# A change to a kernel

A Trainium2 kernel in Tile. Each change is traced through the code before it is run; then its result is given, and at the end why.

## The inputs

From the reference program:

~~~python
kernel_name = 'mk_adaln_ffn_d1_seqx_r4_8bed85'
~~~

The reference program's inputs, by name, type and shape:

~~~text
x: float32 [64, 64, 1024]
cond_128: float32 [64, 128]
fside_S_0: float32 [64]
L0_cond_weight: float32 [64, 16, 9]
L0_cond_c_weight: float32 [64, 128]
L0_ffn_gate: float32 [8, 16]
L0_ffn_kernel: float32 [1024, 1024]
L0_ffn_bias: float32 [1024]
L0_ffn_lora_A: float32 [16, 32, 1024]
L0_ffn_lora_B: float32 [16, 1024, 32]
L0_ffn_lora_A_shared: float32 [32, 1024]
L0_ffn_lora_B_shared: float32 [1024, 32]
~~~

## The kernel

This version passes the check below.

~~~python
from contextlib import ExitStack
import concourse.bass as bass
import concourse.tile as tile
from concourse import mybir
from concourse.masks import make_identity
from concourse._compat import with_exitstack
F32 = mybir.dt.float32
F32R = mybir.dt.float32r
ALU = mybir.AluOpType
ACTF = mybir.ActivationFunctionType
PSUM = bass.MemoryType.PSUM
P = 128
NS, C, L = 64, 64, 1024
G, CG, OG, KW = 4, 16, 16, 9
D = 1024
NB, NL, R = 8, 16, 32
NT = NS // 2
BT = NT // NB
JB = 129
CH = ((0, 352), (352, 320), (672, 352))
CA = 1
DS = 3 * R
NBIAS = 2
E = mybir.EngineType
ORDERED = (E.PE, E.SP)
AW = 8 * R
@with_exitstack
def adaln_ffn(ctx: ExitStack, tc: tile.TileContext, xt, x, tw, w0, w1, w2, la, lb, gt,
              las, lbs, cw, ct, fs, bias, out):
    nc = tc.nc
    wsrc = (w0, w1, w2)
    const = ctx.enter_context(tc.tile_pool(name="const", bufs=1))
    pcv = ctx.enter_context(tc.tile_pool(name="pcv", bufs=2, space=PSUM))
    pmm = ctx.enter_context(tc.tile_pool(name="pmm", bufs=6, space=PSUM))
    raw = ctx.enter_context(tc.tile_pool(name="raw", bufs=7))
    dram = ctx.enter_context(tc.tile_pool(name="dram", bufs=2, space=bass.MemoryType.DRAM))
    work = ctx.enter_context(tc.tile_pool(name="work", bufs=2))
    def f32(t):
        return t.bitcast(F32)
    def hi_of(dst, src):
        nc.scalar.copy(dst, src)
    def lo_of(dst, src, hi, eng=None):
        (eng or nc.vector).tensor_tensor(dst, src, f32(hi), ALU.subtract)
    xin, xsp = {}, {}
    def load(i, g=0, n=G):
        if i not in xin:
            xin[i] = work.tile([P, G, 2, JB], F32, tag="xt", name=f"xt{i}", bufs=2)
        nc.sync.dma_start(xin[i][:, g:g + n], xt[i][:, g:g + n])
    def split(i, g=0, n=G, eng=None):
        if i not in xsp:
            xsp[i] = [work.tile([P, G, 2, JB], F32R, tag=t, name=f"{t}{i}", bufs=2) for t in ("xh", "xl")]
        t, (h, l) = xin[i], xsp[i]
        s = slice(g, g + n)
        hi_of(h[:, s], t[:, s])
        lo_of(l[:, s], t[:, s], h[:, s], eng)
    th = const.tile([P, 2, G, P], F32R, name="th")
    tl = const.tile([P, 2, G, P], F32R, name="tl")
    cadd = const.tile([P, G, NS], F32, name="cadd")
    cps, zs, ysp = {}, {}, {}
    def conv(i, hf):
        h, l = xsp[i]
        ps = pcv.tile([P, 2, 2, P], F32, tag="cv", name=f"cv{i}_{hf}")
        cps[i, hf] = ps
        for gg in range(2):
            g = 2 * hf + gg
            prods = [(kt, a, b) for a, b in ((th, h), (tl, h), (th, l)) for kt in range(2)]
            for n, (kt, a, b) in enumerate(prods):
                nc.tensor.matmul(ps[:, gg], a[:, kt, g, :], b[:, g, :, kt:kt + P],
                                 start=(n == 0), stop=(n == len(prods) - 1))
    def turned(i, hf, act=False):
        if hf == 0:
            zs[i] = (work.tile([P, G, 2, P], F32, tag="v", name=f"v{i}", bufs=1),
                     work.tile([P, 8, P], F32, tag="z", name=f"z{i}", bufs=1))
        v, z = zs[i]
        g0 = 2 * hf
        ps = cps.pop((i, hf))
        if act:
            for gg in range(2):
                for n in range(2):
                    m = 2 * i + n
                    nc.scalar.activation(v[:, g0 + gg, n], ps[:, gg, n], ACTF.Identity,
                                         bias=cadd[:, g0 + gg, m:m + 1])
        else:
            c = cadd[:, g0:g0 + 2, 2 * i:2 * i + 2]
            nc.vector.tensor_tensor(v[:, g0:g0 + 2], ps, c.unsqueeze(3).to_broadcast([P, 2, 2, P]), ALU.add)
        nc.vector.transpose(
            z[:, :, hf * 64:hf * 64 + 64].rearrange("p k (m o) -> p m k o", o=OG),
            v[:, g0:g0 + 2].rearrange("p g n j -> p (g n j)"))
    def halves(i, m=0, n=P):
        if i not in ysp:
            ysp[i] = [work.tile([P, 8, P], F32R, tag=t, name=f"{t}{i}", bufs=2) for t in ("yh", "yl")]
        yh, yl = ysp[i]
        z = zs[i][1][:, :, m:m + n]
        hi_of(yh[:, :, m:m + n], z)
        lo_of(yl[:, :, m:m + n], z, yh[:, :, m:m + n])
    sar = work.tile([DS, 8, P], F32, tag="xr", name="sar", bufs=2)
    sbr = work.tile([DS, D], F32, tag="xr", name="sbr", bufs=2)
    sa = work.tile([DS, 8, P], F32R, tag="ot", name="sa", bufs=2)
    sb = work.tile([DS, D], F32R, tag="ot", name="sb", bufs=2)
    def shared(dst, src, q, eng=None):
        hi_of(dst, src)
        rows = slice(q * R, q * R + R)
        lo_of(dst[rows], src[rows], dst[rows], eng)
    wh = [const.tile([P, 8, 352], F32R, name=f"wh{c}") for c in range(3)]
    wl = [const.tile([P, 8, 352], F32R, name=f"wl{c}") for c in range(3)]
    wst = {}
    def wload(c, k0, to=None):
        wr = raw.tile([P, 2, CH[c][1]], F32, tag="st", name=f"wr{c}_{k0}") if to is None else to
        nc.sync.dma_start(wr, wsrc[c][:, k0:k0 + 2, :])
        wst[c, k0] = wr
    pf = {}
    def fmm(c, k0, pool=(pcv, "cv")):
        c0, n = CH[c]
        for k in (k0, k0 + 1):
            pf[c, k] = pool[0].tile([P, n], F32, tag=pool[1], name=f"pf{c}_{k}")
            nc.tensor.matmul(pf[c, k], sa[:, k, :], sb[:, c0:c0 + n], start=True, stop=True)
    def fold(c, k0, eng=None, fill=()):
        n = CH[c][1]
        wr = wst.pop((c, k0))
        for k in (k0, k0 + 1):
            nc.vector.tensor_tensor(wr[:, k - k0, :], wr[:, k - k0, :], pf.pop((c, k)), ALU.add)
            for w, m in fill[k - k0:k - k0 + 1]:
                mix(0, w, (m,))
        h, l = wh[c][:, k0:k0 + 2, :n], wl[c][:, k0:k0 + 2, :n]
        hi_of(h, wr)
        lo_of(l, wr, h, eng)
    lora = [const.tile([P, NL, AW], F32, name="lora_a")]
    gat = const.tile([P, NL, NB], F32, name="gat")
    def lload(w, n0, n):
        nc.sync.dma_start(lora[w][:, n0:n0 + n, :], (la, lb)[w][:, n0:n0 + n, :])
    bst = [const.tile([DS + NBIAS, D], F32R, name=f"bst{n}") for n in range(2)]
    eff = {}
    def mix(b, w, ns):
        if b not in eff:
            eff[b] = work.tile([P, 2, AW], F32, tag="eff", name=f"eff{b}", bufs=2)
        e = eff[b][:, w]
        for n in ns:
            if n == 0:
                nc.vector.tensor_scalar(e, lora[w][:, 0], gat[:, 0, b:b + 1], None, ALU.mult)
            else:
                nc.vector.scalar_tensor_tensor(e, lora[w][:, n], gat[:, n, b:b + 1], e, ALU.mult, ALU.add)
    def put_a(b):
        e = eff[b][:, 0].rearrange("p (k r) -> p k r", r=R)
        h = wh[CA][:, :, 320:352]
        hi_of(h, e)
        lo_of(wl[CA][:, :, 320:352], e, h)
    def put_b(b, q=nc.gpsimd):
        t = work.tile([P, 2, AW], F32R, tag="bhl", name=f"bhl{b}", bufs=1)
        hi_of(t[:, 0], eff[b][:, 1])
        lo_of(t[:, 1], eff[b][:, 1], t[:, 0])
        sc = dram.tile([P, 2, AW], F32, tag="bsc", name=f"bsc{b}")
        q.dma_start(sc, f32(t))
        for n, part in enumerate((0, 1, 0)):
            q.dma_start(
                f32(bst[b % 2][n * R:n * R + R, :]).rearrange("r (c d) -> r c d", d=AW),
                sc[:, part].rearrange("(c r) d -> r c d", r=R))
    axt = [const.tile([DS + NBIAS, P], F32R, name=f"axt{n}") for n in range(2)]
    ident = const.tile([P, P], F32, name="ident")
    acc, axs, xrs, ots = {}, {}, {}, {}
    def residual(i):
        xrs[i] = work.tile([P, D], F32, tag="xr", name=f"xr{i}", bufs=2)
        nc.sync.dma_start(xrs[i], x[i * P:(i + 1) * P, :])
    def product(i, c, ks=range(8)):
        yh, yl = ysp[i]
        n = CH[c][1]
        m = n + R if c == CA else n
        if ks[0] == 0:
            acc[i, c] = pmm.tile([P, 352], F32, tag="mm", name=f"mm{i}_{c}")
        ps = acc[i, c]
        for k in ks:
            for q, (a, b) in enumerate(((yh, wh), (yh, wl), (yl, wh))):
                nc.tensor.matmul(ps[:, :m], a[:, k, :], b[c][:, k, :m],
                                 start=(k == 0 and q == 0), stop=(k == 7 and q == 2))
    def lora_out(i):
        axs[i] = work.tile([P, 3, R], F32, tag="axs", name=f"axs{i}")
        nc.scalar.copy(axs[i], acc[i, CA][:, 320:352].unsqueeze(1).to_broadcast([P, 3, R]))
    def turn(i):
        pt = pcv.tile([DS, P], F32, tag="cv", name=f"pt{i}")
        nc.tensor.transpose(pt, axs.pop(i).rearrange("p a r -> p (a r)"), ident)
        at = axt[i % 2]
        hi_of(at[0:DS, :], pt)
        lo_of(at[2 * R:3 * R, :], pt[2 * R:3 * R, :], at[2 * R:3 * R, :])
    def finish(i, c):
        c0, n = CH[c]
        if i not in ots:
            ots[i] = work.tile([P, D], F32, tag="ot", name=f"ot{i}", bufs=2)
        ot, ps = ots[i], acc.pop((i, c))
        nc.tensor.matmul(ps[:, :n], axt[i % 2], bst[(i // BT) % 2][:, c0:c0 + n],
                         start=False, stop=True, skip_group_check=True)
        nc.vector.tensor_tensor(ot[:, c0:c0 + n], ps[:, :n], xrs[i][:, c0:c0 + n], ALU.add)
    def store(i, c0=0, n=D):
        nc.scalar.dma_start(out[i * P:(i + 1) * P, c0:c0 + n], ots[i][:, c0:c0 + n])
    twr = work.tile([P, 2, G, P], F32, tag="v", name="twr", bufs=1)
    cwt = work.tile([P, G, P], F32, tag="eff", name="cwt", bufs=2)
    ctt = const.tile([P, NS], F32, name="ctt")
    fst = const.tile([P, G], F32, name="fst")
    bia = const.tile([P, 8], F32, name="bia")
    bih = const.tile([P, NBIAS, 8], F32R, name="bih")
    nc.gpsimd.dma_start(ctt, ct)
    nc.gpsimd.dma_start(cwt, cw)
    nc.gpsimd.dma_start(fst, fs)
    nc.gpsimd.dma_start(gat, gt)
    nc.gpsimd.dma_start(bia, bias)
    for t in axt:
        nc.gpsimd.memset(f32(t[DS:DS + NBIAS, :]), 1.0)
    make_identity(nc, ident)
    n0 = CH[0][1]
    for g in (0, 2):
        nc.sync.dma_start(twr[:, :, g:g + 2], tw[:, :, g:g + 2])
        load(0, g, 2)
    nc.sync.dma_start(sar, las)
    nc.sync.dma_start(sbr[:, :n0], lbs[:, :n0])
    wload(0, 0)
    load(1)
    wload(0, 2)
    wload(0, 4)
    wload(0, 6)
    nc.sync.dma_start(sbr[:, n0:], lbs[:, n0:])
    for k0 in range(0, 8, 2):
        wload(2, k0)
    lload(0, 0, 8)
    lload(0, 8, 8)
    for k0 in range(0, 4, 2):
        wload(1, k0)
    load(2)
    lora.append(const.tile([P, NL, AW], F32, name="lora_b"))
    lload(1, 0, 8)
    for k0 in range(4, 8, 2):
        wload(1, k0)
    lload(1, 8, 8)
    load(3)
    pool, early = nc.gpsimd, (pmm, "mm")
    for g in (0, 2):
        s = (slice(None), slice(None), slice(g, g + 2))
        hi_of(th[s], twr[s])
        lo_of(tl[s], twr[s], th[s])
        split(0, g, 2)
    shared(sa, sar, 2)
    shared(sb[:, :n0], sbr[:, :n0], 1, pool)
    hi_of(bih[:, 0, :], bia)
    lo_of(bih[:, 1, :], bia, bih[:, 0, :])
    for t in bst:
        for n in range(NBIAS):
            nc.gpsimd.dma_start(f32(t[DS + n:DS + n + 1, :]).rearrange("o (p d) -> o p d", p=P), f32(bih[:, n, :]))
    conv(0, 0)
    pc = pmm.tile([P, G, NS], F32, tag="mm", name="pc")
    for g in range(G):
        nc.tensor.matmul(pc[:, g, :], cwt[:, g, :], ctt, start=True, stop=True)
    nc.vector.tensor_tensor(cadd, pc, fst.unsqueeze(2).to_broadcast([P, G, NS]), ALU.add)
    conv(0, 1)
    fmm(0, 0, early)
    fmm(0, 2, early)
    split(1, eng=pool)
    turned(0, 0, True)
    fold(0, 0, pool)
    turned(0, 1, True)
    conv(1, 0)
    fmm(0, 4, early)
    halves(0, 0, 64)
    halves(0, 64, 64)
    fold(0, 2)
    fold(0, 4, pool)
    conv(1, 1)
    fmm(0, 6, early)
    turned(1, 0, True)
    fold(0, 6)
    shared(sb[:, n0:], sbr[:, n0:], 1)
    turned(1, 1, True)
    product(0, 0, range(0, 2))
    fmm(2, 0, early)
    product(0, 0, range(2, 5))
    fmm(2, 2, early)
    product(0, 0, range(5, 8))
    halves(1)
    fold(2, 0, pool)
    fmm(2, 4)
    fold(2, 2, pool)
    product(1, 0, range(0, 3))
    fold(2, 4, pool, ((0, 0), (0, 1)))
    fmm(2, 6)
    product(1, 0, range(3, 6))
    fold(2, 6, None, ((0, 2), (0, 3)))
    fmm(1, 0)
    product(1, 0, range(6, 8))
    fold(1, 0, pool, ((0, 4), (0, 5)))
    product(0, 2, range(0, 3))
    fmm(1, 2)
    fold(1, 2, pool, ((0, 6), (0, 7)))
    product(0, 2, range(3, 6))
    mix(0, 0, range(8, 9))
    fmm(1, 4)
    product(0, 2, range(6, 8))
    split(2)
    fold(1, 4, pool, ((0, 9), (0, 10)))
    mix(0, 0, range(11, 12))
    product(1, 2, range(0, 2))
    fmm(1, 6)
    fold(1, 6, None, ((0, 12), (0, 13)))
    mix(0, 0, range(14, 16))
    put_a(0)
    product(1, 2, range(2, 8))
    conv(2, 0)
    conv(2, 1)
    mix(0, 1, range(0, 16))
    put_b(0, nc.sync)
    product(0, 1)
    turned(2, 0, True)
    turned(2, 1, True)
    lora_out(0)
    halves(2)
    split(3)
    residual(0)
    residual(1)
    product(1, 1)
    lora_out(1)
    turn(0)
    turn(1)
    for i in range(2, NT):
        b, q = divmod(i, BT)
        fill = []
        if b + 1 < NB and q < BT - 1:
            for n in range(NL * q // (BT - 1) if b else 0, NL * (q + 1) // (BT - 1)):
                fill += [(0, n), (1, n)]
        def filler(n):
            for w, m in fill[:n]:
                mix(b + 1, w, (m,))
            del fill[:n]
        if i + 2 < NT:
            load(i + 2)
        residual(i)
        if i + 1 < NT:
            conv(i + 1, 0)
            conv(i + 1, 1)
        if i == 2:
            for j in range(2):
                for c in (0, 2, 1):
                    finish(j, c)
            store(0)
        store(i - 1)
        if i + 1 < NT:
            turned(i + 1, 0)
            turned(i + 1, 1)
            filler(3)
            halves(i + 1)
        if i + 2 < NT:
            split(i + 2, eng=pool)
        filler(2)
        product(i, 1)
        lora_out(i)
        product(i, 0, range(0, 4))
        turn(i)
        product(i, 0, range(4, 8))
        finish(i, 1)
        finish(i, 0)
        if b + 1 < NB and q == BT - 1:
            put_a(b + 1)
        filler(len(fill))
        if b + 1 < NB and q == BT - 2:
            put_b(b + 1)
        product(i, 2)
        finish(i, 2)
    store(NT - 1)
    last = {}
    nosync = mybir.DependencyInfo(mybir.DependencyClass.NoSync, mybir.DependencyReason.DATA)
    for ins in list(nc.cur_bb.bb.instructions):
        if ins.engine in ORDERED:
            if ins.engine in last:
                tc.add_manual_dep(ins, last[ins.engine].name, nosync, reason="issue order")
            last[ins.engine] = ins
def kernel(x, cond_128, fside_S_0, L0_cond_weight, L0_cond_c_weight, L0_ffn_gate, L0_ffn_kernel,
           L0_ffn_bias, L0_ffn_lora_A, L0_ffn_lora_B, L0_ffn_lora_A_shared, L0_ffn_lora_B_shared):
    import numpy as np
    import concourse.bacc as bacc
    from concourse.bass_utils import run_bass_kernel_spmd
    f = np.float32
    x, cond, fside, w, c_w, gate, kern, bias, lo_a, lo_b, sh_a, sh_b = (
        np.asarray(a) for a in (
            x, cond_128, fside_S_0, L0_cond_weight, L0_cond_c_weight, L0_ffn_gate, L0_ffn_kernel,
            L0_ffn_bias, L0_ffn_lora_A, L0_ffn_lora_B, L0_ffn_lora_A_shared, L0_ffn_lora_B_shared))
    xp = np.zeros((NS, C, 8 * JB), f)
    xp[:, :, 4:4 + L] = x
    xt = xp.reshape(NT, 2, G, CG, JB, 8).transpose(0, 5, 3, 2, 1, 4).reshape(NT, P, G, 2, JB)
    tw = np.zeros((8, CG, 2, G, 8, OG), f)
    wg = w.reshape(G, OG, CG, KW)
    for kt in range(2):
        for ti in range(8):
            for to in range(8):
                k = 8 * kt + ti - to
                if 0 <= k < KW:
                    tw[ti, :, kt, :, to, :] = wg[:, :, :, k].transpose(2, 0, 1)
    tw = tw.reshape(P, 2, G, P)
    wk = kern.reshape(4, 32, 4, 2, D).transpose(2, 1, 0, 3, 4).reshape(P, 8, D)
    ws = [wk[:, :, c0:c0 + n] for c0, n in CH]
    la = lo_a.reshape(NL, R, 4, 32, 4, 2).transpose(4, 3, 0, 2, 5, 1).reshape(P, NL, AW)
    lb = lo_b.reshape(NL, 4, AW, R).transpose(1, 3, 0, 2).reshape(P, NL, AW)
    gt = np.broadcast_to(gate.T.reshape(1, NL, NB), (P, NL, NB))
    las = sh_a.reshape(R, 4, 32, 4, 2).transpose(0, 1, 4, 3, 2).reshape(R, D)
    las = np.concatenate([las] * 3)
    lbs = np.concatenate([sh_b.T] * 3)
    cw = np.broadcast_to(c_w.T.reshape(P, G, 1, OG), (P, G, 8, OG)).reshape(P, G, P)
    fs = np.broadcast_to(fside.reshape(G, 1, OG), (G, 8, OG)).reshape(G, P).T
    xr = x.reshape(NT, 2, G, OG, L).transpose(0, 2, 1, 3, 4).reshape(NS * C, L)
    given = [xt, xr, tw, *ws, la, lb, gt, las, lbs, cw, cond.T, fs, bias.reshape(P, 8)]
    nc = bacc.Bacc("TRN2", target_bir_lowering=False, num_devices=1)
    arrays, args = {}, []
    for n, a in enumerate(given):
        a = np.ascontiguousarray(a)
        arrays[f"in_{n}_dram"] = a
        args.append(nc.dram_tensor(f"in_{n}_dram", a.shape, mybir.dt.from_np(a.dtype), kind="ExternalInput").ap())
    args.append(nc.dram_tensor("out_0_dram", (NS * C, D), F32, kind="ExternalOutput").ap())
    with tile.TileContext(nc) as tc:
        adaln_ffn(tc, *args)
    r = run_bass_kernel_spmd(nc, [arrays], core_ids=[0])
    return np.ascontiguousarray(
        r.results[0]["out_0_dram"].reshape(NT, G, 2, OG, L).transpose(0, 2, 1, 3, 4)).reshape(NS, C, L)
~~~

## The check

Each version is built for the chip and then run in the instruction-level simulator with its race detector on. The run must end, and the outputs must be finite and agree with the reference within bounds. A version can fail by a data race, a semaphore race, a deadlock, NaN or inf, wrong values, a read of memory that it has not written, or a refusal by the build. The simulator fills memory that was never written with NaN and refuses most reads of bytes that still belong to an earlier tile. Tile gives a tile its slot at its first write; tiles of one tag take their slots in the order in which the code first writes them, while other ready work may be reordered; a deadlock over slots is found when the kernel is built.

## Change 1, to the kernel above

~~~diff
--- before.py
+++ after.py
@@ -22,7 +22,7 @@
 DS = 3 * R
 NBIAS = 2
 E = mybir.EngineType
-ORDERED = (E.PE, E.SP)
+ORDERED = (E.PE, E.DVE, E.SP, E.Activation, E.Pool)
 AW = 8 * R
 @with_exitstack
 def adaln_ffn(ctx: ExitStack, tc: tile.TileContext, xt, x, tw, w0, w1, w2, la, lb, gt,
@@ -67,7 +67,7 @@
             for n, (kt, a, b) in enumerate(prods):
                 nc.tensor.matmul(ps[:, gg], a[:, kt, g, :], b[:, g, :, kt:kt + P],
                                  start=(n == 0), stop=(n == len(prods) - 1))
-    def turned(i, hf, act=False):
+    def evac(i, hf, act=False):
         if hf == 0:
             zs[i] = (work.tile([P, G, 2, P], F32, tag="v", name=f"v{i}", bufs=1),
                      work.tile([P, 8, P], F32, tag="z", name=f"z{i}", bufs=1))
@@ -83,16 +83,23 @@
         else:
             c = cadd[:, g0:g0 + 2, 2 * i:2 * i + 2]
             nc.vector.tensor_tensor(v[:, g0:g0 + 2], ps, c.unsqueeze(3).to_broadcast([P, 2, 2, P]), ALU.add)
+    def turned(i, hf, act=None):
+        if act is not None:
+            evac(i, hf, act)
+        v, z = zs[i]
+        g0 = 2 * hf
         nc.vector.transpose(
             z[:, :, hf * 64:hf * 64 + 64].rearrange("p k (m o) -> p m k o", o=OG),
             v[:, g0:g0 + 2].rearrange("p g n j -> p (g n j)"))
-    def halves(i, m=0, n=P):
+    def halves(i, m=0, n=P, hi=True, lo=True):
         if i not in ysp:
             ysp[i] = [work.tile([P, 8, P], F32R, tag=t, name=f"{t}{i}", bufs=2) for t in ("yh", "yl")]
         yh, yl = ysp[i]
         z = zs[i][1][:, :, m:m + n]
-        hi_of(yh[:, :, m:m + n], z)
-        lo_of(yl[:, :, m:m + n], z, yh[:, :, m:m + n])
+        if hi:
+            hi_of(yh[:, :, m:m + n], z)
+        if lo:
+            lo_of(yl[:, :, m:m + n], z, yh[:, :, m:m + n])
     sar = work.tile([DS, 8, P], F32, tag="xr", name="sar", bufs=2)
     sbr = work.tile([DS, D], F32, tag="xr", name="sbr", bufs=2)
     sa = work.tile([DS, 8, P], F32R, tag="ot", name="sa", bufs=2)
@@ -114,16 +121,16 @@
         for k in (k0, k0 + 1):
             pf[c, k] = pool[0].tile([P, n], F32, tag=pool[1], name=f"pf{c}_{k}")
             nc.tensor.matmul(pf[c, k], sa[:, k, :], sb[:, c0:c0 + n], start=True, stop=True)
-    def fold(c, k0, eng=None, fill=()):
-        n = CH[c][1]
-        wr = wst.pop((c, k0))
+    def fadd(c, k0, fill=()):
+        wr = wst[c, k0]
         for k in (k0, k0 + 1):
             nc.vector.tensor_tensor(wr[:, k - k0, :], wr[:, k - k0, :], pf.pop((c, k)), ALU.add)
             for w, m in fill[k - k0:k - k0 + 1]:
                 mix(0, w, (m,))
-        h, l = wh[c][:, k0:k0 + 2, :n], wl[c][:, k0:k0 + 2, :n]
-        hi_of(h, wr)
-        lo_of(l, wr, h, eng)
+        hi_of(wh[c][:, k0:k0 + 2, :CH[c][1]], wr)
+    def flo(c, k0, eng=None):
+        n = CH[c][1]
+        lo_of(wl[c][:, k0:k0 + 2, :n], wst.pop((c, k0)), wh[c][:, k0:k0 + 2, :n], eng)
     lora = [const.tile([P, NL, AW], F32, name="lora_a")]
     gat = const.tile([P, NL, NB], F32, name="gat")
     def lload(w, n0, n):
@@ -191,7 +198,7 @@
     def store(i, c0=0, n=D):
         nc.scalar.dma_start(out[i * P:(i + 1) * P, c0:c0 + n], ots[i][:, c0:c0 + n])
     twr = work.tile([P, 2, G, P], F32, tag="v", name="twr", bufs=1)
-    cwt = work.tile([P, G, P], F32, tag="eff", name="cwt", bufs=2)
+    cwt = const.tile([P, G, OG], F32, name="cwt")
     ctt = const.tile([P, NS], F32, name="ctt")
     fst = const.tile([P, G], F32, name="fst")
     bia = const.tile([P, 8], F32, name="bia")
@@ -199,20 +206,21 @@
     nc.gpsimd.dma_start(ctt, ct)
     nc.gpsimd.dma_start(cwt, cw)
     nc.gpsimd.dma_start(fst, fs)
+    nc.gpsimd.dma_start(bia, bias)
     nc.gpsimd.dma_start(gat, gt)
-    nc.gpsimd.dma_start(bia, bias)
     for t in axt:
         nc.gpsimd.memset(f32(t[DS:DS + NBIAS, :]), 1.0)
     make_identity(nc, ident)
     n0 = CH[0][1]
-    for g in (0, 2):
-        nc.sync.dma_start(twr[:, :, g:g + 2], tw[:, :, g:g + 2])
-        load(0, g, 2)
+    nc.sync.dma_start(twr[:, :, 0:2], tw[:, :, 0:2])
+    load(0, 0, 2)
     nc.sync.dma_start(sar, las)
     nc.sync.dma_start(sbr[:, :n0], lbs[:, :n0])
+    nc.sync.dma_start(twr[:, :, 2:4], tw[:, :, 2:4])
+    load(0, 2, 2)
     wload(0, 0)
+    wload(0, 2)
     load(1)
-    wload(0, 2)
     wload(0, 4)
     wload(0, 6)
     nc.sync.dma_start(sbr[:, n0:], lbs[:, n0:])
@@ -230,82 +238,110 @@
     lload(1, 8, 8)
     load(3)
     pool, early = nc.gpsimd, (pmm, "mm")
-    for g in (0, 2):
+    def wsplit(g):
         s = (slice(None), slice(None), slice(g, g + 2))
         hi_of(th[s], twr[s])
         lo_of(tl[s], twr[s], th[s])
         split(0, g, 2)
+    cwe = work.tile([P, G, P], F32, tag="eff", name="cwe", bufs=2)
+    nc.vector.tensor_copy(cwe.rearrange("p g (t o) -> p g t o", o=OG),
+                          cwt.unsqueeze(2).to_broadcast([P, G, 8, OG]))
+    pc = pmm.tile([P, G, NS], F32, tag="mm", name="pc")
+    for g in range(G):
+        nc.tensor.matmul(pc[:, g, :], cwe[:, g], ctt, start=True, stop=True)
+    wsplit(0)
+    nc.vector.tensor_tensor(cadd, pc, fst.unsqueeze(2).to_broadcast([P, G, NS]), ALU.add)
+    hi_of(bih[:, 0, :], bia)
+    lo_of(bih[:, 1, :], bia, bih[:, 0, :])
+    conv(0, 0)
     shared(sa, sar, 2)
     shared(sb[:, :n0], sbr[:, :n0], 1, pool)
-    hi_of(bih[:, 0, :], bia)
-    lo_of(bih[:, 1, :], bia, bih[:, 0, :])
+    wsplit(2)
+    fmm(0, 0, early)
+    fmm(0, 2, early)
+    conv(0, 1)
+    evac(0, 0, True)
+    fadd(0, 0)
+    turned(0, 0)
+    flo(0, 0, pool)
+    halves(0, 0, 64, lo=False)
+    evac(0, 1)
+    split(1, eng=pool)
+    halves(0, 0, 64, hi=False)
+    turned(0, 1)
+    halves(0, 64, 64, lo=False)
+    fmm(0, 4, early)
+    fadd(0, 2)
+    halves(0, 64, 64, hi=False)
+    conv(1, 0)
+    fadd(0, 4)
+    flo(0, 2, pool)
+    fmm(0, 6, early)
+    conv(1, 1)
+    evac(1, 0, True)
+    fadd(0, 6)
+    product(0, 0, range(0, 2))
+    flo(0, 4)
+    evac(1, 1, True)
+    shared(sb[:, n0:], sbr[:, n0:], 1, pool)
+    turned(1, 0)
+    flo(0, 6, pool)
+    turned(1, 1)
+    product(0, 0, range(2, 4))
+    fmm(2, 0, early)
+    halves(1)
+    product(0, 0, range(4, 6))
+    fmm(2, 2, early)
+    fadd(2, 0)
+    flo(2, 0, pool)
+    fadd(2, 2)
+    flo(2, 2, pool)
+    product(0, 0, range(6, 8))
+    fmm(2, 4)
+    fadd(2, 4)
+    product(1, 0, range(0, 3))
+    fmm(2, 6)
+    fadd(2, 6)
+    flo(2, 4, pool)
+    product(1, 0, range(3, 6))
+    fmm(1, 0)
+    flo(2, 6)
+    fadd(1, 0, ((0, 0), (0, 1)))
+    flo(1, 0, pool)
+    mix(0, 0, (2, 3))
+    product(1, 0, range(6, 8))
+    fmm(1, 2)
+    fadd(1, 2, ((0, 4), (0, 5)))
+    flo(1, 2, pool)
+    mix(0, 0, (6, 7))
+    product(0, 2)
+    split(2, eng=pool)
+    fmm(1, 4)
+    fadd(1, 4, ((0, 8), (0, 9)))
+    flo(1, 4, pool)
+    mix(0, 0, (10, 11))
+    product(1, 2, range(0, 4))
+    fmm(1, 6)
+    fadd(1, 6, ((0, 12), (0, 13)))
+    mix(0, 0, (14,))
+    flo(1, 6)
+    mix(0, 0, (15,))
+    put_a(0)
+    product(1, 2, range(4, 8))
+    conv(2, 0)
+    conv(2, 1)
+    evac(2, 0, True)
+    evac(2, 1, True)
     for t in bst:
         for n in range(NBIAS):
-            nc.gpsimd.dma_start(f32(t[DS + n:DS + n + 1, :]).rearrange("o (p d) -> o p d", p=P), f32(bih[:, n, :]))
-    conv(0, 0)
-    pc = pmm.tile([P, G, NS], F32, tag="mm", name="pc")
-    for g in range(G):
-        nc.tensor.matmul(pc[:, g, :], cwt[:, g, :], ctt, start=True, stop=True)
-    nc.vector.tensor_tensor(cadd, pc, fst.unsqueeze(2).to_broadcast([P, G, NS]), ALU.add)
-    conv(0, 1)
-    fmm(0, 0, early)
-    fmm(0, 2, early)
-    split(1, eng=pool)
-    turned(0, 0, True)
-    fold(0, 0, pool)
-    turned(0, 1, True)
-    conv(1, 0)
-    fmm(0, 4, early)
-    halves(0, 0, 64)
-    halves(0, 64, 64)
-    fold(0, 2)
-    fold(0, 4, pool)
-    conv(1, 1)
-    fmm(0, 6, early)
-    turned(1, 0, True)
-    fold(0, 6)
-    shared(sb[:, n0:], sbr[:, n0:], 1)
-    turned(1, 1, True)
-    product(0, 0, range(0, 2))
-    fmm(2, 0, early)
-    product(0, 0, range(2, 5))
-    fmm(2, 2, early)
-    product(0, 0, range(5, 8))
-    halves(1)
-    fold(2, 0, pool)
-    fmm(2, 4)
-    fold(2, 2, pool)
-    product(1, 0, range(0, 3))
-    fold(2, 4, pool, ((0, 0), (0, 1)))
-    fmm(2, 6)
-    product(1, 0, range(3, 6))
-    fold(2, 6, None, ((0, 2), (0, 3)))
-    fmm(1, 0)
-    product(1, 0, range(6, 8))
-    fold(1, 0, pool, ((0, 4), (0, 5)))
-    product(0, 2, range(0, 3))
-    fmm(1, 2)
-    fold(1, 2, pool, ((0, 6), (0, 7)))
-    product(0, 2, range(3, 6))
-    mix(0, 0, range(8, 9))
-    fmm(1, 4)
-    product(0, 2, range(6, 8))
-    split(2)
-    fold(1, 4, pool, ((0, 9), (0, 10)))
-    mix(0, 0, range(11, 12))
-    product(1, 2, range(0, 2))
-    fmm(1, 6)
-    fold(1, 6, None, ((0, 12), (0, 13)))
-    mix(0, 0, range(14, 16))
-    put_a(0)
-    product(1, 2, range(2, 8))
-    conv(2, 0)
-    conv(2, 1)
-    mix(0, 1, range(0, 16))
+            nc.sync.dma_start(f32(t[DS + n:DS + n + 1, :]).rearrange("o (p d) -> o p d", p=P), f32(bih[:, n, :]))
+    mix(0, 1, range(0, 12))
+    turned(2, 0)
+    mix(0, 1, range(12, 14))
+    turned(2, 1)
+    mix(0, 1, range(14, 16))
     put_b(0, nc.sync)
     product(0, 1)
-    turned(2, 0, True)
-    turned(2, 1, True)
     lora_out(0)
     halves(2)
     split(3)
@@ -314,7 +350,6 @@
     product(1, 1)
     lora_out(1)
     turn(0)
-    turn(1)
     for i in range(2, NT):
         b, q = divmod(i, BT)
         fill = []
@@ -332,14 +367,15 @@
             conv(i + 1, 0)
             conv(i + 1, 1)
         if i == 2:
+            turn(1)
             for j in range(2):
                 for c in (0, 2, 1):
                     finish(j, c)
             store(0)
         store(i - 1)
         if i + 1 < NT:
-            turned(i + 1, 0)
-            turned(i + 1, 1)
+            turned(i + 1, 0, False)
+            turned(i + 1, 1, False)
             filler(3)
             halves(i + 1)
         if i + 2 < NT:
@@ -397,7 +433,7 @@
     las = sh_a.reshape(R, 4, 32, 4, 2).transpose(0, 1, 4, 3, 2).reshape(R, D)
     las = np.concatenate([las] * 3)
     lbs = np.concatenate([sh_b.T] * 3)
-    cw = np.broadcast_to(c_w.T.reshape(P, G, 1, OG), (P, G, 8, OG)).reshape(P, G, P)
+    cw = c_w.T.reshape(P, G, OG)
     fs = np.broadcast_to(fside.reshape(G, 1, OG), (G, 8, OG)).reshape(G, P).T
     xr = x.reshape(NT, 2, G, OG, L).transpose(0, 2, 1, 3, 4).reshape(NS * C, L)
     given = [xt, xr, tw, *ws, la, lb, gt, las, lbs, cw, cond.T, fs, bias.reshape(P, 8)]
~~~

### Trace

1. Hunks in order.
- `ORDERED` gains DVE, Activation and Pool: every instruction on these engines is chained to its predecessor in written order.
- `turned` splits into `evac` (PSUM "cv" to `v`) and `turned` (transpose to `z`).
- `halves` gains `hi` and `lo` flags (tags "yh", "yl").
- `fold` splits into `fadd` (add, hi) and `flo` (lo, pops `wst`).
- `cwt` becomes const [128,4,16]; `bia` and `gat` loads swap.
- SP loads are reordered.
- The prologue is rewritten: new `cwe` (tag "eff"), `pc` first, bias DMAs into `bst` move from Pool to SP and later.
- `turn(1)` moves into trip i=2; the loop calls `turned(.., False)`.
- Host `cw` is [128,4,16].

2. With five chained engines, a deadlock over slots needs an instruction whose slot is released only by an access made in that instruction or written later. If every slot is freed by earlier-written code, written order is itself a schedule. Each tag is tested for that below; tags allocated from SP are then traced by engine.

3. "mm", 6 slots. Allocations: `pc`(1), pf0_0..pf0_3 (5). `pc` is read by the `cadd` add early; `fadd(0,0)` frees two: live 2. `fmm(0,4)`: 4. `fadd(0,2)`, `fadd(0,4)`: 0. `fmm(0,6)` 2, freed by `fadd(0,6)`. mm0_0 1, `fmm(2,0)` 3, `fmm(2,2)` 5, `fadd(2,0)`, `fadd(2,2)`: 1. Then mm1_0, mm0_2, mm1_2, mm0_1, mm1_1: 6. The six `finish(j, c)` at i=2 come before `product(2, 1)`. The count never passes 6.

4. "cv", 2 slots. cv0_0, cv0_1 are freed by `evac(0,0)`, `evac(0,1)` before `conv(1,0)`; `evac(1,0)`, `evac(1,1)` precede `fmm(2, 4)`. Each later `fmm` pair is followed by its `fadd` before the next. `conv(2,*)` is freed by `evac(2,*)`. pt0 is written and read in `turn(0)`. Live: 0 at loop entry.

5. Trip i=2: `conv(3, 0)` takes slot one, `conv(3, 1)` slot two. Then the moved `turn(1)` runs `pt = pcv.tile([DS, P], F32, tag="cv")` and the PE transpose: a third live "cv" tile. Which reads free cv3_0 or cv3_1? Only `evac(3, hf)` inside `turned(3, hf, False)`, a DVE `tensor_tensor`, written after the six `finish` calls.

6. Can that evac run early? DVE is now chained. DVE order in trip 2: `lo_of` of `turn(1)` (reads pt1), the six `finish` adds, then `evac(3,0)`. So `evac(3,0)` follows `lo_of(at[64:96], pt[64:96], ...)`, which needs pt1 written, which needs a slot, which needs `evac(3,0)` or `evac(3,1)` done. That is a cycle: transpose pt1 → slot → evac(3,0) → DVE chain → lo_of reading pt1 → transpose pt1.

7. Could PE write pt1 ahead of the convolutions? PE is in `ORDERED`; the `conv(3,1)` matmuls are written before the transpose, and tiles of one tag are first written in code order. cv3_1 therefore holds its slot before pt1 asks. The finish adds give a second path: `finish(0, 0)`'s matmul sits behind the transpose on PE and its DVE add precedes the evac. The cycle exists on every schedule.

8. In the old code `turn(1)` stood before the loop, with no "cv" tile live. In other trips `turn(i)` comes after `turned(i+1, 0/1)`: at i=5, cv6_0 and cv6_1 are evacuated before pt5; at i=31 there is no conv. Only pt1 is caught.

9. "st", 7 slots, 12 loads, all written before compute. wr0_0..wr0_6, wr2_0, wr2_2, wr2_4 take seven. wr2_6 waits for `flo(0,0)`, wr1_0 for `flo(0,2)`, wr1_2 for `flo(0,4)`. On SP these need only earlier loads (`sar`, `sbr[:, :n0]`, `twr`, xt0, xt1, wr0_0..wr0_6). `load(2)` needs `split(0, *)`; wr1_4 and wr1_6 need `flo(0,6)` and `flo(2,0)`, whose inputs, `sbr[:, n0:]` and wr2_0, precede them. `load(3)` needs `split(1)`. The `lload(0, *)` after wr2_6 are first read at `fadd(1,0)`, after `flo(0,0)`. No cycle here.

10. "v", 1 slot: `twr` is last read by `wsplit(2)`, before `evac(0,0)` writes v0. `evac(1,0,True)` follows `turned(0,1)`; `evac(2,0)` follows `turned(1,1)`. "z": `turned(1,0)` follows the last `halves(0,64,64,hi=False)`; `turned(2,0)` follows `halves(1)`. "yh"/"yl": `halves(2)` needs `product(0,1)`, written just before. All are backward references.

11. "eff", 2 slots: `cwe` then eff0, eff1; `cwe` is read only by the four `pc` matmuls. "xh"/"xl": `split(2)` follows `conv(0,*)`, `split(3)` follows `conv(1,*)`. "xr": `residual(2)` on SP waits for `finish(0,*)`, written later, but nothing behind it on SP in trip 2 feeds those finishes; it only stalls behind the cycle of step 6.

12. Values. `cwe[p,g,(t o)] = cwt[p,g,o]` reproduces the old host broadcast over t = 0..7; it is an SBUF fp32 DVE copy of 512 elements, a legal operand, and `cwe[:, g]` is [128,128]. `pc` is 4×64×4 = 1024 bytes, inside a bank. `cadd` is written before every evac. `mix(0,0,·)` covers 0,1 | 2,3 | 4,5 | 6,7 | 8,9 | 10,11 | 12,13 | 14 | 15 in order; `mix(0,1,·)` covers 0..15. `product(0,0,range(0,2))` follows `flo(0,0)`, (2,4) follows `flo(0,2)`, (4,6) and (6,8) follow `flo(0,4)`, `flo(0,6)`. `product(0,2)` follows `flo(2,6)`; `product(0,1)` follows `flo(1,6)` and `put_a(0)`. `conv(0,0)` reads groups 0..1 from `wsplit(0)`.

13. Engines and space. `flo(.., pool)` and `shared(sb[:, n0:], .., pool)` touch SBUF only, as GpSimd requires per the Trainium skill, "PSUM — Partial Sum Buffer". The bias DMAs on SP go through `f32(...)` on both sides, so no cast is asked of that queue; `bih` is written early, and `finish` reads `bst` later. SBUF grows by `cwt`, 256 bytes per partition; `cwe` takes the 2048-byte "eff" slot that old `cwt` held.

14. Weighing. The prologue tags, values and operands close. The one certain fault is steps 5 to 7: pt1 asks for a third "cv" slot while both holders are released only by DVE work chained behind readers of pt1. A deadlock over slots is found at build, so it should come before any run-time fault. A build refusal for space from the 256 added bytes is a small remaining possibility. The forecast is a deadlock.

Verdict before the run: it deadlocks (chance of passing: 3 in 100).

### Result

The version deadlocked.

~~~text
DeadlockException: Deadlock detected!
Tile pt1_650 (needed by I-651, InstMatmult from kernel.py::186) is waiting for a slot of tag 'cv' of pool 'pcv' (bufs=2); all of that tag's slots are held by cv3_0_624, cv3_1_637.
Tile xr2_622 (needed by I-623, InstDMACopy from kernel.py::169) is waiting for a slot of tag 'xr' of pool 'work' (bufs=2); all of that tag's slots are held by xr0_585, xr1_587.
If the tiles on a line above must be live at the same time, raise bufs= for their tag or give some of them another tag.
  line 447, in kernel: with tile.TileContext(nc) as tc:
~~~

## Trying a fix

Steps 5 to 7 found this fault: `pt1_650` is their third "cv" tile, and `cv3_0_624` and `cv3_1_637` are the two holders. The `xr2_622` line is step 11's stalled `residual(2)`. `turn(1)` must be written before the second convolution claims its slot.

~~~diff
--- before.py
+++ after.py
@@ -366,7 +366,8 @@
         if i + 1 < NT:
             conv(i + 1, 0)
+            if i == 2:
+                turn(1)
             conv(i + 1, 1)
         if i == 2:
-            turn(1)
             for j in range(2):
                 for c in (0, 2, 1):
~~~

cv3_0 and pt1 fill the two "cv" slots. cv3_1 then waits for the reads in `turn(1)`, whose inputs come from `product(1, 1)` and `lora_out(1)`, all written earlier. The six finishes follow and free "mm" and "xr", so `residual(2)` proceeds. No tile or byte is added. `turn(1)` stays in trip 2, behind one convolution. What remains is a fault the deadlock hid, such as the SP bias copies or a race in the new prologue. Chance of passing: 88 in 100.

The patched version passed the check.

The run confirms that the reordered trip passes with all five engines chained; the patched version was not run on a chip. The patch cures the fault. It gives up part of an overlap: `conv(3, 1)` follows the transpose and waits for its readers. "must be written before the second convolution" is too strong: by the code, writing `turn(1)`, the six finishes and then `store(0)` and `store(i - 1)` after `turned(3, 1, False)` would also serve (not run). The stores must move too, because they look up `ots` entries that `finish` creates.

## Why change 1 failed

The deciding rule comes from the slot rule and the code: a full tag frees a slot only through a holder's accesses that can run before the waiting tile is written, and written order on a chained engine counts among what holds them back. Before the change, `turn(1)` stood ahead of the loop, with both earlier convolutions already evacuated. More slots are no way out: `pcv` and `pmm` already take 2 + 6 of the 8 PSUM banks.

On a chip. The build stops while the instructions are being ordered, so no program exists and nothing reaches a chip.

The trace in hindsight. Steps 5 to 7 decided the case, and step 11 foresaw the second line of the message. Step 2 says that each tag is tested, which is false: "ot", "axs", "bhl" and "bsc" are never traced. Step 14 left SBUF space open without a sum. The patched version keeps the same `cwt` and `cwe` tiles and builds, which settles that doubt. Its pass also supports the value checks of step 12 in the simulator. It keeps all five engines chained, so the prologue slot counts of steps 3, 4 and 9 to 11 are borne out as far as a build without deadlock can show.

To carry over. When a call that allocates a pool tile is moved, or an engine is added to a written-order chain, count the live tiles of that tag at the new place against `bufs`. If the tag is full, check that for at least one holder no releasing access is held, by written order, by data or otherwise, behind the write or a read of the new tile.
